# A change to a kernel

A Trainium2 kernel in Tile. Each change is traced through the code before it is run; then its result is given, and at the end why.

## The inputs

From the reference program:

~~~python
kernel_name = 'mk_hybrid_d1_jaxref_r4_ea9ce1'
~~~

The reference program's inputs, by name, type and shape:

~~~text
L0_attn_a_x: float32 [4, 1024, 512]
L0_attn_a_in_proj_w: float32 [2192, 512]
L0_attn_a_conv_w: float32 [1152, 4]
L0_attn_a_conv_b: float32 [1152]
L0_attn_a_dt_bias: float32 [16]
L0_attn_a_A_log: float32 [16]
L0_attn_a_D: float32 [16]
L0_attn_a_norm_w: float32 [1024]
L0_attn_a_out_proj_w: float32 [512, 1024]
L0_attn_b_in_proj_w: float32 [512, 2368]
L0_attn_b_conv_w: float32 [1280, 4]
L0_attn_b_conv_b: float32 [1280]
L0_attn_b_A_log: float32 [64]
L0_attn_b_D: float32 [64]
L0_attn_b_dt_bias: float32 [64]
L0_attn_b_norm_w: float32 [1024]
L0_attn_b_out_proj_w: float32 [1024, 512]
L0_ffn_in_gamma: float32 [512]
L0_ffn_in_beta: float32 [512]
L0_ffn_agg_w: float32 [512, 512]
L0_ffn_agg_b: float32 [512]
L0_ffn_pn_gamma: float32 [512]
L0_ffn_pn_beta: float32 [512]
L0_ffn_d1_w: float32 [512, 2048]
L0_ffn_d1_b: float32 [2048]
L0_ffn_d2_w: float32 [2048, 512]
L0_ffn_d2_b: float32 [512]
L0_ffn_bc_w: float32 [512, 512]
L0_ffn_bc_b: float32 [512]
L0_ffn_gate_w: float32 [512, 512]
L0_ffn_gate_b: float32 [512]
L0_ffn_out_gamma: float32 [512]
L0_ffn_out_beta: float32 [512]
~~~

## The kernel

This version passes the check below. Parts that the changes do not touch are left out, as marked.

~~~python
from contextlib import ExitStack
import concourse.bass as bass
import concourse.tile as tile
from concourse import mybir
from concourse.masks import make_identity
from concourse._compat import with_exitstack
F32 = mybir.dt.float32
BF16 = mybir.dt.bfloat16
F16 = mybir.dt.float16
AF = mybir.ActivationFunctionType
ALU = mybir.AluOpType
PSUM = bass.MemoryType.PSUM
P = 128
GC = 2
GT = GC * P
D = 512
KD = D // P
E = 1024
KE = E // P
FF = 2048
KF = FF // P
TAPS = 4
HIST = TAPS - 1
A_MIN = -200.0
A_SCALE = 2.0**-40
A_LOG_MAX = 88.0
A_ROUND = 1.5 * 2.0**15
LO_SCALE = 2.0**10
LOG_TERMS = [0.24393907, 0.21398561, 0.28620207, 0.3999871, 0.6666668, 2.0]
MASKED = -(2.0**15)
class Mixer:
    def __init__(self, name, heads, state, c_at, mup_z, mup_conv, eps, norm_after_gate):
        self.name = name
        self.heads = heads
        self.head = E // heads
        self.state = state
        self.mup_z = mup_z
        self.mup_conv = mup_conv
        self.eps = eps
        self.norm_after_gate = norm_after_gate
        self.conv = E + 2 * state
        self.tiles = self.conv // P
        self.z0 = 0
        self.h0 = E
        self.bc0 = 2 * E
        self.dt0 = E + self.conv
        self.cols = self.dt0 + heads
        self.c_tile, self.c_part = c_at
MIX_A = Mixer("a", 16, 64, (KE, 64), 1.0, 1.0, 1e-6, True)
MIX_B = Mixer("b", 64, 128, (KE + 1, 0), 0.25, 0.5, 1e-5, False)
# ... lines 51 to 88 left out
):
    nc = tc.nc
    NB, S, _ = x.shape
    NCH = S // P
    NT = NB * NCH
    const = ctx.enter_context(tc.tile_pool(name="const", bufs=1))
    xp = ctx.enter_context(tc.tile_pool(name="xp", bufs=6, reuse_waits="tile"))
    dr = ctx.enter_context(tc.tile_pool(name="dr", bufs=1, space=bass.MemoryType.DRAM))
    wts = ctx.enter_context(tc.tile_pool(name="wts", bufs=1))
    pp = ctx.enter_context(tc.tile_pool(name="pp", bufs=2, reuse_waits="tile"))
# ... lines 99 to 101 left out
    for part in ("a", "b"):
        streams.append([dr.tile([P, D], F32, tag=f"x{part}{i}", name=f"x{part}{i}") for i in range(NT)])
    streams.append([out_rows[i] for i in range(NT)])
    def load_x(src, i, name):
        t = xp.tile([P, D], F32, tag="x", name=name)
        nc.sync.dma_start(t, src[i])
        return t
    def load_big(tag, shape, src, name, parts):
        t = wts.tile(shape, F32, tag=tag, name=name)
        v = src.rearrange("(k p) n -> p k n", p=P)
        for i, (k0, k1, n0, n1) in enumerate(parts):
            eng = nc.sync if i % 2 == 0 else nc.gpsimd
            eng.dma_start(t[:, k0:k1, n0:n1], v[:, k0:k1, n0:n1])
        return t
    first_x = [load_x(x_rows, i, f"x_first{i}") for i in range(GC)]
    ident = const.tile([P, P], F32, tag="ident", name="ident")
    make_identity(nc, ident)
    ones = const.tile([P, P], F32, tag="ones", name="ones")
    nc.vector.memset(ones, 1.0)
    le = const.tile([P, P], F32, tag="le", name="le")
    nc.gpsimd.affine_select(
        out=le, in_=ones, compare_op=ALU.is_ge, fill=0.0, base=0, pattern=[[1, P]], channel_multiplier=-1
    )
    gt = const.tile([P, P], F32, tag="gt", name="gt")
    nc.gpsimd.affine_select(
        out=gt, in_=ones, compare_op=ALU.is_gt, fill=0.0, base=0, pattern=[[-1, P]], channel_multiplier=1
    )
    later = const.tile([P, P], BF16, tag="later", name="later")
    nc.vector.tensor_scalar(later, le, 1.0, -MASKED, ALU.subtract, ALU.mult)
    ident16 = const.tile([P, P], BF16, tag="ident16", name="ident16")
    nc.vector.tensor_copy(ident16, ident)
    neg_half = const.tile([P, 1], F32, tag="neg_half", name="neg_half")
    nc.vector.memset(neg_half, -0.5)
    def rsqrt(v):
        nc.gpsimd.tensor_tensor(v, v, neg_half[: v.shape[0]], ALU.pow)
    def layer_stats(pool, src, eps, tag, name, out=None):
        n = src.shape[0]
        st = pool.tile([P, 6], F32, tag=f"st_{tag}", name=f"st_{name}")
        nc.vector.bn_stats(st[:n], src)
        mv = pool.tile([P, 2], F32, tag=f"mv_{tag}", name=f"mv_{name}") if out is None else out
        nc.vector.bn_aggr(mv[:n], st[:n])
        nc.vector.tensor_scalar_add(mv[:n, 1:2], mv[:n, 1:2], eps)
        rsqrt(mv[:n, 1:2])
        return mv[:n]
    def normalize(dst, src, mv):
        nc.vector.tensor_scalar(dst, src, mv[:, 0:1], mv[:, 1:2], ALU.subtract, ALU.mult)
    def mixer(m, in_w, conv_w, conv_b, dt_bias, A_log, Dv, norm_w, out_w, src, dst, first, stats, last_step=None):
        NH, HD, N = m.heads, m.head, m.state
        HB = 4
        HT = P // HD
        HALF = NH // 2
        CT = max(HD, 32)
        CG = P // CT
        HC = CT // HD
        HW = 2 * HC - 1
        TS = NH // 16
        HP = max(NH, 32)
        LB = 4
        SH = P // N
        SW = E // SH
        NE = 2 * NH + NH // SH
        def state_at(half):
            return (slice(half * N, half * N + N), slice(0, 512)) if SH == 2 else (slice(0, N), slice(half * 512, half * 512 + 512))
        stack = ExitStack()
        with stack:
            wk = stack.enter_context(tc.tile_pool(name=f"wk_{m.name}", bufs=1, reuse_waits="tile"))
            sm = stack.enter_context(tc.tile_pool(name=f"sm_{m.name}", bufs=2, reuse_waits="tile"))
            p_mm = stack.enter_context(tc.tile_pool(name=f"mm_{m.name}", bufs=7, space=PSUM))
            p_y = stack.enter_context(tc.tile_pool(name=f"y_{m.name}", bufs=1, space=PSUM))
            dram = stack.enter_context(tc.tile_pool(name=f"cs_{m.name}", bufs=2, space=bass.MemoryType.DRAM))
            def mm(name):
                return p_mm.tile([P, 512], F32, tag="mm", name=name)
            cuts = [(m.z0, 256), (m.bc0, m.cols), (m.h0, m.h0 + 512), (m.h0 + 512, m.bc0), (256, m.h0)]
            w_in = load_big(
                "w1", [P, KD, m.cols], in_w, f"w_in_{m.name}", [(0, KD, n0, n1) for n0, n1 in cuts]
            )
            cw = wk.tile([P, m.tiles, TAPS], F32, tag="cw", name=f"cw_{m.name}")
            nc.sync.dma_start(cw, conv_w)
            cb = wk.tile([P, m.tiles], F32, tag="cb", name=f"cb_{m.name}")
            nc.sync.dma_start(cb, conv_b)
            nw = wk.tile([P, KE], F32, tag="nw", name=f"nw_{m.name}")
            nc.sync.dma_start(nw, norm_w)
            dtb = wk.tile([P, NH], F32, tag="dtb", name=f"dtb_{m.name}")
            nc.sync.dma_start(dtb, dt_bias.partition_broadcast(P))
            Ab = wk.tile([P, NH], F32, tag="Ab", name=f"Ab_{m.name}")
            nc.sync.dma_start(Ab, A_log.partition_broadcast(P))
            Dc = wk.tile([P, KE], F32, tag="Dc", name=f"Dc_{m.name}")
            d_heads = Dv.rearrange("(e h) -> h e", h=HT)
            for h in range(HT):
                nc.sync.dma_start(
                    Dc[h * HD : (h + 1) * HD, :], d_heads[h : h + 1, :].to_broadcast([HD, KE])
                )
            w_out = load_big("w2", [P, KE, D], out_w, f"w_out_{m.name}", [(0, KE, 0, D)])
            nc.vector.tensor_scalar_mul(cw, cw, 0.5 * m.mup_conv)
            nc.vector.tensor_scalar_mul(cb, cb, 0.5)
            nc.vector.tensor_scalar_min(Ab, Ab, A_LOG_MAX)
            nc.scalar.activation(Ab, Ab, AF.Exp)
            nc.vector.tensor_scalar_mul(Ab, Ab, -A_SCALE)
            for e in range(KE):
                nc.vector.tensor_scalar_mul(w_out[:, e, :], w_out[:, e, :], nw[:, e : e + 1])
            hdts = [
                wk.tile([P, NH // HC, HW, HD], F32, tag=f"hdt{i}", name=f"hdt_{m.name}_{i}") for i in range(2)
            ]
            if HC > 1:
                for t in hdts:
                    nc.gpsimd.memset(t, 0.0)
            eye = ident.rearrange("p (r w) -> p r w", w=32)
            flags = wk.tile([P, 2 * HB + 3], F32, tag="flags", name=f"flags_{m.name}")
            for i, at in enumerate(
                [slice(2 + h + 10 * lo, 7 + h + 10 * lo, 4) for lo in (0, 1) for h in range(HB)]
                + [slice(10 * lo, 10 * lo + 2) for lo in (0, 1)]
                + [slice(20, 21)]
            ):
                nc.vector.tensor_reduce(flags[:, i : i + 1], eye[:, :, at], mybir.AxisListType.XY, ALU.add)
            heads4, first2, row20 = flags[:, :HB], flags[:, 2 * HB : 2 * HB + 1], flags[:, 2 * HB + 2 :]
            nc.vector.scalar_tensor_tensor(
                heads4, flags[:, HB : 2 * HB], 1.0 / LO_SCALE, heads4, ALU.mult, ALU.add
            )
            nc.vector.scalar_tensor_tensor(
                first2, flags[:, 2 * HB + 1 : 2 * HB + 2], 1.0 / LO_SCALE, first2, ALU.mult, ALU.add
            )
            pasts, sums = [], []
            for i in range(2):
                past = wk.tile([P, TS, P], F16, tag=f"past{i}", name=f"past_{m.name}_{i}")
                nc.vector.tensor_scalar_mul(
                    past.rearrange("p t s -> p (t s)"), first2.to_broadcast([P, TS * P]), -1.0
                )
                nc.vector.tensor_scalar(past[:, :, 64:], past[:, :, 64:], row20, None, ALU.add)
                upto = wk.tile([P, TS, HB, P], F16, tag=f"upto{i}", name=f"upto_{m.name}_{i}")
                for t in range(TS):
                    nc.vector.tensor_copy(upto[:, t], heads4.unsqueeze(2).to_broadcast([P, HB, P]))
                    nc.vector.scalar_tensor_tensor(
                        upto[:, t, :, :64],
                        row20.unsqueeze(1).to_broadcast([P, HB, 64]),
                        MASKED,
                        upto[:, t, :, :64],
                        ALU.mult,
                        ALU.add,
                    )
                pasts.append(past)
                sums.append(upto)
            sign = wk.tile([P, 1], F32, tag="sign", name=f"sign_{m.name}")
            nc.vector.memset(sign, -1.0)
            nc.vector.memset(sign[HP : 2 * HP], -LO_SCALE)
            gc = 0.5 * m.mup_z
            later_on = []
            def catch_up():
                while later_on:
                    later_on.pop(0)()
            small = []
            def large(*args, **kw):
                nc.tensor.matmul(*args, **kw)
                if small:
                    small.pop(0)()
            def finish(part):
                while any(p is part for p, _ in pending):
                    small.pop(0)()
            pending = []
            def defer(part, steps, first=False):
                runs = []
                for n, step in enumerate(steps):
                    last = n == len(steps) - 1
                    if last:
                        pending.append((part, None))
                    def run(step=step, last=last):
                        step()
                        if last:
                            pending[:] = [p for p in pending if p[0] is not part]
                    runs.append(run)
                small[:] = runs + small if first else small + runs
            class Group:
                def __init__(self, b, g):
                    self.b, self.g = b, g
                    self.tag = f"{m.name}_{b}_{g}"
                    self.xs = []
                    self.early = {}
                    for c in range(GC):
                        i = b * NCH + g * GC + c
                        self.xs.append(first[i] if i < len(first) else load_x(src, i, f"x_{self.tag}_{c}"))
                    tiles = [b * NCH + g * GC + c for c in range(GC)]
                    self.steps = [] if last_step is None else [last_step(i, x) for i, x in zip(tiles, self.xs)]
            def norm(f, prev):
                tag = f.tag
                mv = sm.tile([P, GC, 3], F32, tag="mv_x", name=f"mv_{tag}")
                def measure(c):
                    st = sm.tile([P, 6], F32, tag="st_x", name=f"st_{tag}_{c}")
                    nc.vector.bn_stats(st, f.xs[c])
                    nc.vector.bn_aggr(mv[:, c, 0:2], st)
                    nc.vector.tensor_scalar_add(mv[:, c, 1:2], mv[:, c, 1:2], 1e-5)
                    rsqrt(mv[:, c, 1:2])
# ... lines 292 to 305 left out
                for c in range(GC):
                    nc.vector.scalar_tensor_tensor(mv[:, c, 2:3], mv[:, c, 0:1], -1.0, mv[:, c, 1:2], ALU.mult, ALU.mult)
                    xn = wk.tile([P, D], F32, tag="xn", name=f"xn_{tag}_{c}", bufs=2)
# ... lines 309 to 314 left out
                xnT = f.xnT = wk.tile([P, KD, HIST + GT], F32, tag="xnT", name=f"xnT_{tag}", bufs=3)
# ... lines 316 to 319 left out
                def turn(c, k, tps={}):
                    if k == 0:
                        tps[c] = mm(f"tpx_{tag}_{c}")
                    nc.tensor.transpose(tps[c][:, k * P : (k + 1) * P], xns[c][:, k * P : (k + 1) * P], ident)
                    if k == KD - 1:
                        nc.scalar.copy(
                            xnT[:, :, HIST + c * P : HIST + (c + 1) * P], tps[c].rearrange("p (k t) -> p k t", k=KD)
                        )
                defer(xnT, [lambda c=c, k=k: turn(c, k) for c in range(GC) for k in range(KD)])
                yield
            def front(f, behind):
# ... lines 331 to 333 left out
                f.Bc = wk.tile([N, GT], F32, tag="Bc", name=f"Bc_{tag}", bufs=2)
                f.Cc = wk.tile([P, GT], F32, tag="Cc", name=f"Cc_{tag}", bufs=2)
                f.hs = []
                us = {}
                def convolve(j):
# ... lines 339 to 347 left out
                    u = us[j] = wk.tile([P, GT], F32, tag="u", name=f"u_{tag}_{j}", bufs=3)
# ... lines 349 to 355 left out
                def silu(j):
                    u = us.pop(j)
                    th = wk.tile([P, GT], F32, tag="th", name=f"th_{tag}_{j}", bufs=2)
# ... lines 359 to 369 left out
                    if j % 2 == 0:
                        f.hs.append(wk.tile([P, 2, GT], F32, tag="h", name=f"h_{tag}_{j}", bufs=8))
                    nc.vector.scalar_tensor_tensor(f.hs[-1][:, j % 2, :], th, 1.0, u, ALU.add, ALU.mult)
                v = sm.tile([P, GC, NH], F32, tag="v", name=f"v_{tag}", bufs=1)
                pds = []
                def project_dt(c, k):
                    if k == 0:
                        pds.append(mm(f"pd_{tag}_{c}"))
                    nc.tensor.matmul(
                        pds[c][:, :NH],
                        xnT[:, k, HIST + c * P : HIST + (c + 1) * P],
                        w_in[:, k, m.dt0 : m.dt0 + NH],
                        start=(k == 0),
                        stop=(k == KD - 1),
                    )
                    if k == KD - 1:
                        nc.vector.tensor_add(v[:, c, :], pds[c][:, :NH], dtb)
# ... lines 387 to 389 left out
                def gate(n):
# ... lines 391 to 403 left out
                    if q == 1:
                        tz = wk.tile([P, 512], F32, tag="t2k", name=f"tz_{tag}_{rr}", bufs=4)
                        nc.scalar.activation(tz, pz, AF.Tanh, scale=gc)
                        later_on.append(lambda: gated(pz, tz))
                def gated(pz, tz):
                    z = wk.tile([P, 2, GT], F32, tag="z", name=f"z_{tag}_{len(f.zs)}", bufs=7)
                    nc.vector.scalar_tensor_tensor(z.rearrange("p e t -> p (e t)"), tz, 1.0, pz, ALU.add, ALU.mult)
                    f.zs.append(z)
                def softplus():
                    finish(v)
                    dt = f.dt = sm.tile([P, GC, NH], F32, tag="dt", name=f"dt_{tag}")
# ... lines 415 to 417 left out
                    exu = wk.tile([P, 512], F32, tag="t2k", name=f"exu_{tag}", bufs=4)
# ... lines 419 to 434 left out
                    a = f.a = sm.tile([P, GC, NH], F32, tag="a", name=f"a_{tag}")
                    nc.vector.tensor_mul(a, dt, Ab.unsqueeze(1).to_broadcast([P, GC, NH]))
                    nc.vector.tensor_scalar(a, a, A_MIN * A_SCALE, 1.0 / A_SCALE, ALU.max, ALU.mult)
                    parts = wk.tile([P, 512], F32, tag="t2k", name=f"parts_{tag}", bufs=4)
# ... lines 439 to 456 left out
                    ncs = wk.tile([P, 512], F32, tag="t2k", name=f"ncs_{tag}", bufs=4)
                    two = wk.tile([P, 2, GT], F16, tag="two", name=f"two_{tag}")
# ... lines 459 to 461 left out
                    f.cs = dram.tile([GC, 2 * HP // 4, 2, 4, P], F16, tag="cs", name=f"csd_{tag}")
# ... lines 463 to 489 left out
            def heads_of(ap):
                return ap.rearrange("p (h d) -> p h d", d=HD)
            def over_head(ap, parts, n):
                return ap.unsqueeze(2).to_broadcast([parts, n, HD])
            def packed(t, n):
                return t[:, n, 0::2, :]
            def lay_sums(f, c):
                k = f.b * NCH + f.g * GC + c
                past, upto = pasts[k % 2], sums[k % 2]
                upto = upto.rearrange("(r w) t h l -> r w t h l", w=32)
                for i in range(2):
                    rows = f.cs[c, i * HP // 4 : (i * HP + NH) // 4].rearrange("(t r) j h l -> t r j h l", r=4)
                    for j in range(2):
                        nc.sync.dma_start(upto[:, 10 * i + j], rows[:, :, j].rearrange("t r h l -> r t h l"))
                    for r in range(4):
                        p0 = 32 * r + 10 * i + 2
                        nc.sync.dma_start(past[p0 : p0 + 2 * HB], rows[:, r].rearrange("t j h l -> (j h) t l"))
            state = {"S": None, "tail": iter(())}
            def tail(f, c, sqs):
                i = f.b * NCH + f.g * GC + c
                tag = f"{m.name}_{i}"
                cols = slice(c * P, (c + 1) * P)
                pout = mm(f"pout_{tag}")
                ssq = mm(f"ssq_{tag}")
                for e in range(KE):
                    on = dict(start=(e == 0), stop=(e == KE - 1))
                    nc.tensor.matmul(pout, f.hs[e // 2][:, e % 2, cols], w_out[:, e, :], **on)
                    nc.tensor.matmul(ssq[:, 0:1], sqs[e // 4][:, e % 4, :], ones[:, 0:1], **on)
                po = wk.tile([P, D], F32, tag="t2k", name=f"out_{tag}", bufs=4)
                rs = sm.tile([P, 1], F32, tag="rs", name=f"rs_{tag}", bufs=1)
                def leave():
                    nc.scalar.copy(po, pout)
                    nc.vector.tensor_scalar(rs, ssq[:, 0:1], 1.0 / E, m.eps, ALU.mult, ALU.add)
                    rsqrt(rs)
                later_on.append(leave)
                yield
                nc.vector.tensor_scalar_mul(rs, rs, gc)
                nc.vector.scalar_tensor_tensor(f.xs[c], po, rs, f.xs[c], ALU.mult, ALU.add)
                later_on.append(lambda: nc.scalar.dma_start(dst[i], f.xs[c]))
                layer_stats(sm, f.xs[c], 1e-5, "g", f"g{tag}", out=stats[:, i, 0:2])
                later_on.append(
                    lambda: nc.vector.scalar_tensor_tensor(
                        stats[:, i, 2:3], stats[:, i, 0:1], -1.0, stats[:, i, 1:2], ALU.mult, ALU.mult
                    )
                )
                yield
            def prologue(f, c):
                i = f.b * NCH + f.g * GC + c
                tag = f"{m.name}_{i}"
                cols = slice(c * P, (c + 1) * P)
# ... lines 540 to 558 left out
                def skip(half):
                    for e in range(4 * half, 4 * half + 4):
                        h = f.hs[e // 2][:, e % 2, cols]
                        nc.scalar.activation(h, h, AF.Identity, scale=Dc[:, e : e + 1])
                def sums_of(q):
# ... lines 564 to 582 left out
                    else:
                        nc.tensor.transpose(misc[:, P + NE : P + NE + N], f.Bc[:, cols], ident[:N, :N])
                        Gm = wk.tile([P, P], F32, tag="Gm", name=f"Gm_{tag}", bufs=2)
                        nc.vector.tensor_mul(Gm, misc[:, :P], le)
                        ea = sm.tile([P, NE], F32, tag="ea", name=f"ea_{tag}", bufs=2)
                        nc.scalar.activation(ea, misc[:, P : P + NE], AF.Exp)
                        Bt = wk.tile([P, N], F32, tag="Bt", name=f"Bt_{tag}", bufs=2)
                        nc.scalar.copy(Bt, misc[:, P + NE : P + NE + N])
                        f.early[c] = Gm, ea, Bt
                return [lambda q=q: sums_of(q) for q in range(5)] + [
                    lambda half=half, q=q: turn(half, q) for half in range(2) for q in range(4)
                ]
            def chunk(f, c, following):
                ci = f.g * GC + c
                i = f.b * NCH + ci
                tag = f"{m.name}_{i}"
                cols = slice(c * P, (c + 1) * P)
                begin, end = ci == 0, ci == NCH - 1
                hs, zs, a, Bc, Cc = f.hs, f.zs, f.a, f.Bc, f.Cc
                past, upto = pasts[i % 2], sums[i % 2]
                last = state["tail"]
                hdt = hdts[i % 2]
                finish(f)
                Gm, ea, Bt = f.early[c]
                el, er, et = ea[:, :NH], ea[:, NH : 2 * NH], ea[:, 2 * NH :]
                if c + 1 < GC:
                    defer(f, prologue(f, c + 1))
                def decays(t):
                    sg = [mm(f"seg_{tag}_{t}_{r}").rearrange("p (h l) -> p h l", h=HB) for r in range(4)]
                    for r in range(4):
                        for q in range(2):
                            at = slice(64 * q, 64 * q + 64)
                            nc.tensor.matmul(
                                sg[r][at, :, at],
                                ident16[at, at],
                                later[at, at].unsqueeze(1).to_broadcast([64, HB, 64]),
                                start=True,
                                stop=False,
                                skip_group_check=True,
                            )
                    for r in range(4):
                        rows = slice(32 * r, 32 * r + 21)
                        nc.tensor.matmul(
                            sg[r], past[rows, t, :], upto[rows, t], start=False, stop=True, skip_group_check=True
                        )
                    Ls = []
                    for r0 in (0, 2):
                        L = wk.tile([P, 2, HB, P], F32, tag="L", name=f"L_{tag}_{t}_{r0}", bufs=LB)
                        for r in range(2):
                            nc.scalar.activation(L[:, r], sg[r0 + r], AF.Exp)
                        Ls.append(L)
                    return Ls
                def weigh(Ls):
                    for L in Ls:
                        Lr = L.rearrange("p r h l -> p (r h) l")
                        nc.vector.tensor_mul(Lr, Lr, Gm.unsqueeze(1).to_broadcast([P, 2 * HB, P]))
                def inner(t, Ls, half, py, started):
                    for n in range(2 * HB):
                        if CG == 4:
                            u, cg = divmod(n, CG)
                            e, r, hq = 2 * t + half, cg // 2, cg % 2 * 2 + u
                        else:
                            r, hq = divmod(n, HB)
                            e, cg, u = 4 * half + 2 * r + hq // 2, hq % 2, 0
                        h = e * HT + cg * HC + u
                        nc.tensor.matmul(
                            py[cg * CT : (cg + 1) * CT, e % 4, :],
                            hdt[:, h // HC, u : u + HC, :],
                            Ls[half][:, r, hq, :],
                            start=not started[cg],
                            stop=False,
                            skip_group_check=True,
                        )
                        started[cg] = True
                tmps = []
                def from_state():
# ... lines 659 to 664 left out
                    for half, po in enumerate(pos):
                        tmp = wk.tile([P, 512], F32, tag="yo", name=f"yo_{tag}_{half}", bufs=2)
# ... lines 667 to 670 left out
                def open_y(half):
                    py = p_y.tile([P, 4, P], F32, tag="y", name=f"py_{tag}_{half}")
# ... lines 673 to 684 left out
                def close_y(half, py):
                    sq = wk.tile([P, 4, P], F32, tag="sq", name=f"sq_{tag}_{half}", bufs=2)
# ... lines 687 to 698 left out
                def to_state():
                    if end:
                        state["S"] = None
                        return
                    for q in range(2 // SH):
                        pst = mm(f"pst_{tag}_{q}")
                        for half in range(q, q + SH):
                            rows, hsl = state_at(half)
                            nc.tensor.matmul(
                                pst[rows],
                                Bt,
                                hdr[:, half * 512 : half * 512 + 512],
                                start=True,
                                stop=True,
                                skip_group_check=True,
                            )
                        if begin:
                            nc.vector.tensor_copy(Sp[:, hsl], pst)
                        else:
                            nc.vector.tensor_add(Sp[:, hsl], Sp[:, hsl], pst)
                    state["S"] = Sp
                L0 = decays(0)
                next(last, None)
                if not begin:
                    from_state()
                if not end:
                    hdr = wk.tile([P, E], F32, tag="hdr", name=f"hdr_{tag}")
                    nc.gpsimd.tensor_mul(
                        hdr.rearrange("p (n u d) -> p n u d", u=HC, d=HD),
                        packed(hdt, slice(0, NH // HC)),
                        er.rearrange("p (n u) -> p n u", u=HC).unsqueeze(3).to_broadcast([P, NH // HC, HC, HD]),
                    )
                    if begin:
                        Sp = wk.tile([P, SW], F32, tag="S", name=f"S_{tag}")
                    else:
                        Sp = state["S"]
                        nc.gpsimd.tensor_mul(heads_of(Sp), heads_of(Sp), over_head(et, P, NH // SH))
                yield 2.0
                weigh(L0)
                if CG == 4:
# ... lines 739 to 755 left out
                    weigh(L3)
                    py, on = open_y(1)
                    for half in range(2):
                        inner(2, L2, half, py, on)
                    yield 2.2
                    for half in range(2):
                        inner(3, L3, half, py, on)
                    close_y(1, py)
                else:
                    next(last, None)
                    yield 2.5
                    to_state()
                    yield 2.0
                    for half in range(2):
                        py, on = open_y(half)
                        inner(0, L0, half, py, on)
                        close_y(half, py)
                        yield 3.8
                if following is not None:
                    lay_sums(*following)
                state["tail"] = tail(f, c, sqs)
                yield 2.4
            groups = [(b, g) for b in range(NB) for g in range(NCH // GC)]
            with tc.manual_schedule(
                engines={
                    mybir.EngineType.PE,
                    mybir.EngineType.DVE,
                    mybir.EngineType.Activation,
                    mybir.EngineType.Pool,
                }
            ):
# ... lines 787 to 792 left out
                for n in range(len(groups)):
                    if n + 2 < len(groups):
                        fs.append(Group(*groups[n + 2]))
                    f, ahead, behind = (fs + [None, None])[n : n + 3]
                    pieces = front(ahead, behind) if ahead is not None else iter(())
                    due = 0.0
                    for c in range(GC):
                        following = (f, c + 1) if c + 1 < GC else (None if ahead is None else (ahead, 0))
                        for us in chunk(f, c, following):
                            due += us
# ... lines 803 to 810 left out
                            catch_up()
                    for _ in pieces:
                        catch_up()
                for _ in state["tail"]:
                    catch_up()
    def ffn(r, src, dst, stats):
        CG = P // 32
        KQ = KF // CG
        stack = ExitStack()
        with stack:
            wk = stack.enter_context(tc.tile_pool(name=f"wk_f{r}", bufs=1, reuse_waits="tile"))
            sm = stack.enter_context(tc.tile_pool(name=f"sm_f{r}", bufs=4, reuse_waits="tile"))
            sgs = [dr.tile([P, D], F32, tag=f"sg{i}", name=f"sgd_{r}_{i}") for i in range(NT)] if dst is None else None
            p_tp = stack.enter_context(tc.tile_pool(name=f"tp_f{r}", bufs=2, space=PSUM))
            p_g = stack.enter_context(tc.tile_pool(name=f"g_f{r}", bufs=2, space=PSUM))
            p_t = stack.enter_context(tc.tile_pool(name=f"t_f{r}", bufs=2, space=PSUM))
            p_c = stack.enter_context(tc.tile_pool(name=f"c_f{r}", bufs=2, space=PSUM))
            def row(src, tag, parts=P, pool=wk):
                t = pool.tile([parts, D], F32, tag=tag, name=f"{tag}_{r}", bufs=1)
                nc.gpsimd.dma_start(t, src.partition_broadcast(parts))
                return t
            def col(src, tag, n):
                t = wk.tile([P, n], F32, tag=tag, name=f"{tag}_{r}")
                nc.sync.dma_start(t, src)
                return t
            d2_rows = d2_w.rearrange("(s r) n -> s r n", s=2)
            w_d2b = wk.tile([P, KF // 2, D], F32, tag="d2b_w", name=f"d2b_w_{r}")
            w_agg = wk.tile([P, KD, D], F32, tag="aggbc", name=f"agg_{r}")
            gw = wk.tile([P, KD, D], F32, tag="gw", name=f"gw_{r}")
            nc.gpsimd.dma_start(gw, gate_w.rearrange("(k p) n -> p k n", p=P))
            gb = row(gate_b, "gb")
            ing, inb = col(in_gamma, "ing", KD), col(in_beta, "inb", KD)
            agb, d2b = row(agg_b, "agb", NB), row(d2_b, "d2b", NB)
            png, pnb = col(pn_gamma, "png", KD), col(pn_beta, "pnb", KD)
            d1b = col(d1_b, "d1b", KF)
            nc.sync.dma_start(w_agg, agg_w.rearrange("(k p) n -> p k n", p=P))
            w_d1 = load_big("w1", [P, KD, FF], d1_w, f"d1_{r}", [(0, KD, q * D, (q + 1) * D) for q in range(FF // D)])
            w_d2 = [load_big("w2", [P, KF // 2, D], d2_rows[0], f"d2a_{r}", [(0, KE, 0, D)])]
            nc.gpsimd.dma_start(w_d2b, d2_rows[1].rearrange("(k p) n -> p k n", p=P))
            w_d2.append(w_d2b)
            gam, bet, bcb = row(out_gamma, "gam", pool=pp), row(out_beta, "bet", pool=pp), row(bc_b, "bcb", NB)
            def spread(ap):
                return ap.unsqueeze(2).to_broadcast([P, ap.shape[1], NB])
            def zero_columns(tag, n):
                t = wk.tile([P, n, 32], F32, tag=tag, name=f"{tag}_{r}")
                nc.gpsimd.memset(t, 0.0)
                return t
            tnT = zero_columns("tnT", KD)
            hT = zero_columns("hT", KF)
            sums = wk.tile([P, NB], F32, tag="sums", name=f"sums_{r}")
            nc.vector.tensor_copy(sums, ident[:, 0:NB])
            for g in range(1, CG):
                nc.vector.tensor_add(sums, sums, ident[:, 32 * g : 32 * g + NB])
            def to_columns(src, n, name):
                tp = p_c.tile([P, 512], F32, tag="c", name=name)
                for k in range(n):
                    nc.tensor.transpose(
                        tp[:, k * NB : (k + 1) * NB], src[:, k * P : (k + 1) * P], ident[:NB, :NB]
                    )
                return tp[:, : n * NB].rearrange("p (k b) -> p k b", k=n)
            def bank(name):
                return p_t.tile([P, D], F32, tag="t", name=name)
            def split_project(src, weight, name):
                ps = bank(name)
                n = len(weight)
                for k in range(n // CG):
                    for g in range(CG):
                        kk = g * (n // CG) + k
                        nc.tensor.matmul(
                            ps[32 * g : 32 * (g + 1), :],
                            src[:, kk, :],
                            weight[kk],
                            start=(k == 0),
                            stop=(k == n // CG - 1),
                        )
                rows = wk.tile([P, D], F32, tag="rows", name=f"rows_{name}", bufs=2)
                nc.scalar.copy(rows, ps)
                ps = bank(f"sum_{name}")
                nc.tensor.matmul(ps[:NB], sums, rows, start=True, stop=True)
                return ps[:NB]
            xl = wk.tile([NB, D], F32, tag="row", name=f"xl_{r}")
            for b in range(NB):
                nc.sync.dma_start(xl[b : b + 1, :], src[b * NCH + NCH - 1][P - 1 : P, :])
            for n, eps in enumerate((1e-5, 1e-6)):
                normalize(xl, xl, layer_stats(sm, xl, eps, "l", f"l{n}_{r}"))
            tx = tnT[:, :, :NB]
            nc.vector.tensor_mul(tx, to_columns(xl, KD, f"tpl_{r}"), spread(ing))
            nc.vector.tensor_add(tx, tx, spread(inb))
            th = wk.tile([NB, D], F32, tag="thought", name=f"thought_{r}")
            nc.vector.tensor_add(
                th, split_project(tnT, [w_agg[:, k, :] for k in range(KD)], f"agg_ps_{r}"), agb
            )
            for s in range(4):
                tag = f"{r}_{s}"
                tn = wk.tile([NB, D], F32, tag="row", name=f"tn_{tag}")
                normalize(tn, th, layer_stats(sm, th, 1e-6, "l", f"t{tag}"))
                nc.vector.tensor_mul(tx, to_columns(tn, KD, f"tpt_{tag}"), spread(png))
                nc.vector.tensor_add(tx, tx, spread(pnb))
                ps = bank(f"d1_ps_{tag}")
                for k in range(KD):
                    for g in range(CG):
                        nc.tensor.matmul(
                            ps[32 * g : 32 * (g + 1), :],
                            tnT[:, k, :],
# ... lines 915 to 918 left out
                hr = wk.tile([P, D], F32, tag="rows", name=f"hr_{tag}", bufs=2)
                nc.scalar.copy(hr, ps)
                tp = p_c.tile([P, 512], F32, tag="c", name=f"tph_{tag}")
# ... lines 922 to 933 left out
            def gate(i):
                tag = f"{r}_{i}"
                xi = load_x(src, i, f"x_f{tag}")
                xn = wk.tile([P, D], F32, tag="xn", name=f"xn_f{tag}", bufs=3)
                nc.scalar.activation(xn, xi, AF.Identity, bias=stats[:, i, 2:3], scale=stats[:, i, 1:2])
                tp = p_tp.tile([P, 512], F32, tag="tp", name=f"tpg_{tag}")
                for k in range(KD):
                    nc.tensor.transpose(tp[:, k * P : (k + 1) * P], xn[:, k * P : (k + 1) * P], ident)
                xnT = wk.tile([P, KD, P], F32, tag="xnT", name=f"xnT_f{tag}", bufs=2)
                nc.scalar.copy(xnT.rearrange("p k t -> p (k t)"), tp)
                ps = p_g.tile([P, 512], F32, tag="g", name=f"g_ps_{tag}")
                for k in range(KD):
                    nc.tensor.matmul(ps, xnT[:, k, :], gw[:, k, :], start=(k == 0), stop=(k == KD - 1))
                sg = wk.tile([P, D], F32, tag="sg", name=f"sg_{tag}", bufs=NT if sgs is None else 3)
# ... lines 948 to 955 left out
            w_bc = wk.tile([P, KD, D], F32, tag="aggbc", name=f"bc_{r}")
            nc.sync.dma_start(w_bc, bc_w.rearrange("(k p) n -> p k n", p=P))
            nc.vector.tensor_scalar_mul(bcb, bcb, 0.5)
            thT = wk.tile([P, KD, NB], F32, tag="thT", name=f"thT_{r}")
# ... lines 960 to 963 left out
            hb = wk.tile([NB, D], F32, tag="row", name=f"hb_{r}")
            nc.vector.scalar_tensor_tensor(hb, ps[:NB], 0.5, bcb, ALU.mult, ALU.add)
            hbd = dr.tile([NB, D], F32, tag="hb", name=f"hbd_{r}")
            nc.sync.dma_start(hbd, hb)
            hbc = {}
            def last_step(i, xi):
# ... lines 970 to 972 left out
                if b not in hbc:
                    hbc[b] = pp.tile([P, D], F32, tag="hbc", name=f"hbc_{r}_{b}")
                    nc.sync.dma_start(hbc[b], hbd[b].partition_broadcast(P))
                if sgs is not None:
                    sg = pp.tile([P, D], F32, tag="sgl", name=f"sgl_{tag}")
                    nc.sync.dma_start(sg, sgs[i])
                def steps():
                    nc.vector.scalar_tensor_tensor(sg, sg, 1.0, hbc[b], ALU.add, ALU.mult)
                    if dst is None:
                        o = pp.tile([P, D], F32, tag="o", name=f"o_{tag}", bufs=1)
                    else:
                        o = wk.tile([P, D], F32, tag="xn", name=f"o_{tag}", bufs=3)
# ... lines 985 to 1004 left out
    stats = [pp.tile([P, NT, 3], F32, tag="stats", name=f"stats_{r}") for r in range(2)]
# ... lines 1006 to 1009 left out
def _columns(v):
    return v.reshape(-1, P).T
def _taps(w):
    return w.reshape(-1, P, TAPS).transpose(1, 0, 2)
_A, _B, _F = "L0_attn_a_", "L0_attn_b_", "L0_ffn_"
_INS = [
# ... lines 1016 to 1049 left out
def kernel(**inputs):
# ... lines 1051 to 1055 left out
    for name, lay in _INS:
# ... lines 1057 to 1059 left out
        args.append(nc.dram_tensor(f"in_{name}", a.shape, mybir.dt.from_np(a.dtype), kind="ExternalInput").ap())
    shape = inputs[_A + "x"].shape
    args.append(nc.dram_tensor("out_0", shape, F32, kind="ExternalOutput").ap())
# ... lines 1063 to 1067 left out
~~~

## The check

Each version is built for the chip and then run in the instruction-level simulator with its race detector on. The run must end, and the outputs must be finite and agree with the reference within bounds. A version can fail by a data race, a semaphore race, a deadlock, NaN or inf, wrong values, a read of memory that it has not written, or a refusal by the build. The simulator fills memory that was never written with NaN and refuses most reads of bytes that still belong to an earlier tile. Tile gives a tile its slot at its first write; tiles of one tag take their slots in the order in which the code first writes them, while other ready work may be reordered; a deadlock over slots is found when the kernel is built.

## Change 1, to the kernel above

~~~diff
--- before.py
+++ after.py
@@ -5,7 +5,6 @@
 from concourse.masks import make_identity
 from concourse._compat import with_exitstack
 F32 = mybir.dt.float32
-BF16 = mybir.dt.bfloat16
 F16 = mybir.dt.float16
 AF = mybir.ActivationFunctionType
 ALU = mybir.AluOpType
@@ -27,7 +26,6 @@
 A_ROUND = 1.5 * 2.0**15
 LO_SCALE = 2.0**10
 LOG_TERMS = [0.24393907, 0.21398561, 0.28620207, 0.3999871, 0.6666668, 2.0]
-MASKED = -(2.0**15)
 class Mixer:
     def __init__(self, name, heads, state, c_at, mup_z, mup_conv, eps, norm_after_gate):
         self.name = name
@@ -126,10 +124,6 @@
     nc.gpsimd.affine_select(
         out=gt, in_=ones, compare_op=ALU.is_gt, fill=0.0, base=0, pattern=[[-1, P]], channel_multiplier=1
     )
-    later = const.tile([P, P], BF16, tag="later", name="later")
-    nc.vector.tensor_scalar(later, le, 1.0, -MASKED, ALU.subtract, ALU.mult)
-    ident16 = const.tile([P, P], BF16, tag="ident16", name="ident16")
-    nc.vector.tensor_copy(ident16, ident)
     neg_half = const.tile([P, 1], F32, tag="neg_half", name="neg_half")
     nc.vector.memset(neg_half, -0.5)
     def rsqrt(v):
@@ -175,16 +169,17 @@
             w_in = load_big(
                 "w1", [P, KD, m.cols], in_w, f"w_in_{m.name}", [(0, KD, n0, n1) for n0, n1 in cuts]
             )
+            q = nc.scalar if first else nc.sync
+            Ab = wk.tile([P, NH], F32, tag="Ab", name=f"Ab_{m.name}")
+            q.dma_start(Ab, A_log.partition_broadcast(P))
             cw = wk.tile([P, m.tiles, TAPS], F32, tag="cw", name=f"cw_{m.name}")
-            nc.sync.dma_start(cw, conv_w)
+            q.dma_start(cw, conv_w)
             cb = wk.tile([P, m.tiles], F32, tag="cb", name=f"cb_{m.name}")
-            nc.sync.dma_start(cb, conv_b)
+            q.dma_start(cb, conv_b)
+            dtb = wk.tile([P, NH], F32, tag="dtb", name=f"dtb_{m.name}")
+            q.dma_start(dtb, dt_bias.partition_broadcast(P))
             nw = wk.tile([P, KE], F32, tag="nw", name=f"nw_{m.name}")
             nc.sync.dma_start(nw, norm_w)
-            dtb = wk.tile([P, NH], F32, tag="dtb", name=f"dtb_{m.name}")
-            nc.sync.dma_start(dtb, dt_bias.partition_broadcast(P))
-            Ab = wk.tile([P, NH], F32, tag="Ab", name=f"Ab_{m.name}")
-            nc.sync.dma_start(Ab, A_log.partition_broadcast(P))
             Dc = wk.tile([P, KE], F32, tag="Dc", name=f"Dc_{m.name}")
             d_heads = Dv.rearrange("(e h) -> h e", h=HT)
             for h in range(HT):
@@ -206,19 +201,18 @@
                 for t in hdts:
                     nc.gpsimd.memset(t, 0.0)
             eye = ident.rearrange("p (r w) -> p r w", w=32)
-            flags = wk.tile([P, 2 * HB + 3], F32, tag="flags", name=f"flags_{m.name}")
+            flags = wk.tile([P, 2 * HB + 2], F32, tag="flags", name=f"flags_{m.name}")
             for i, at in enumerate(
                 [slice(2 + h + 10 * lo, 7 + h + 10 * lo, 4) for lo in (0, 1) for h in range(HB)]
                 + [slice(10 * lo, 10 * lo + 2) for lo in (0, 1)]
-                + [slice(20, 21)]
             ):
                 nc.vector.tensor_reduce(flags[:, i : i + 1], eye[:, :, at], mybir.AxisListType.XY, ALU.add)
-            heads4, first2, row20 = flags[:, :HB], flags[:, 2 * HB : 2 * HB + 1], flags[:, 2 * HB + 2 :]
+            heads4, first2 = flags[:, :HB], flags[:, 2 * HB : 2 * HB + 1]
             nc.vector.scalar_tensor_tensor(
                 heads4, flags[:, HB : 2 * HB], 1.0 / LO_SCALE, heads4, ALU.mult, ALU.add
             )
             nc.vector.scalar_tensor_tensor(
-                first2, flags[:, 2 * HB + 1 : 2 * HB + 2], 1.0 / LO_SCALE, first2, ALU.mult, ALU.add
+                first2, flags[:, 2 * HB + 1 :], 1.0 / LO_SCALE, first2, ALU.mult, ALU.add
             )
             pasts, sums = [], []
             for i in range(2):
@@ -226,18 +220,9 @@
                 nc.vector.tensor_scalar_mul(
                     past.rearrange("p t s -> p (t s)"), first2.to_broadcast([P, TS * P]), -1.0
                 )
-                nc.vector.tensor_scalar(past[:, :, 64:], past[:, :, 64:], row20, None, ALU.add)
                 upto = wk.tile([P, TS, HB, P], F16, tag=f"upto{i}", name=f"upto_{m.name}_{i}")
                 for t in range(TS):
                     nc.vector.tensor_copy(upto[:, t], heads4.unsqueeze(2).to_broadcast([P, HB, P]))
-                    nc.vector.scalar_tensor_tensor(
-                        upto[:, t, :, :64],
-                        row20.unsqueeze(1).to_broadcast([P, HB, 64]),
-                        MASKED,
-                        upto[:, t, :, :64],
-                        ALU.mult,
-                        ALU.add,
-                    )
                 pasts.append(past)
                 sums.append(upto)
             sign = wk.tile([P, 1], F32, tag="sign", name=f"sign_{m.name}")
@@ -514,7 +499,10 @@
                 for e in range(KE):
                     on = dict(start=(e == 0), stop=(e == KE - 1))
                     nc.tensor.matmul(pout, f.hs[e // 2][:, e % 2, cols], w_out[:, e, :], **on)
-                    nc.tensor.matmul(ssq[:, 0:1], sqs[e // 4][:, e % 4, :], ones[:, 0:1], **on)
+                    if e >= KE - 2:
+                        nc.tensor.matmul(
+                            ssq[:, 0:1], sqs[0][:, e - KE + 2, :], ones[:, 0:1], start=(e == KE - 2), stop=(e == KE - 1)
+                        )
                 po = wk.tile([P, D], F32, tag="t2k", name=f"out_{tag}", bufs=4)
                 rs = sm.tile([P, 1], F32, tag="rs", name=f"rs_{tag}", bufs=1)
                 def leave():
@@ -610,21 +598,8 @@
                 def decays(t):
                     sg = [mm(f"seg_{tag}_{t}_{r}").rearrange("p (h l) -> p h l", h=HB) for r in range(4)]
                     for r in range(4):
-                        for q in range(2):
-                            at = slice(64 * q, 64 * q + 64)
-                            nc.tensor.matmul(
-                                sg[r][at, :, at],
-                                ident16[at, at],
-                                later[at, at].unsqueeze(1).to_broadcast([64, HB, 64]),
-                                start=True,
-                                stop=False,
-                                skip_group_check=True,
-                            )
-                    for r in range(4):
-                        rows = slice(32 * r, 32 * r + 21)
-                        nc.tensor.matmul(
-                            sg[r], past[rows, t, :], upto[rows, t], start=False, stop=True, skip_group_check=True
-                        )
+                        rows = slice(32 * r, 32 * r + 20)
+                        nc.tensor.matmul(sg[r], past[rows, t, :], upto[rows, t], start=True, stop=True)
                     Ls = []
                     for r0 in (0, 2):
                         L = wk.tile([P, 2, HB, P], F32, tag="L", name=f"L_{tag}_{t}_{r0}", bufs=LB)
@@ -635,7 +610,9 @@
                 def weigh(Ls):
                     for L in Ls:
                         Lr = L.rearrange("p r h l -> p (r h) l")
-                        nc.vector.tensor_mul(Lr, Lr, Gm.unsqueeze(1).to_broadcast([P, 2 * HB, P]))
+                        nc.vector.scalar_tensor_tensor(
+                            Lr, Lr, 1.0, Gm.unsqueeze(1).to_broadcast([P, 2 * HB, P]), ALU.min, ALU.mult
+                        )
                 def inner(t, Ls, half, py, started):
                     for n in range(2 * HB):
                         if CG == 4:
@@ -717,6 +694,7 @@
                         else:
                             nc.vector.tensor_add(Sp[:, hsl], Sp[:, hsl], pst)
                     state["S"] = Sp
+                state.pop("fold", lambda: None)()
                 L0 = decays(0)
                 next(last, None)
                 if not begin:
@@ -773,6 +751,10 @@
                         yield 3.8
                 if following is not None:
                     lay_sums(*following)
+                def fold():
+                    nc.vector.tensor_add(sqs[0], sqs[0], sqs[1])
+                    nc.vector.tensor_add(sqs[0][:, :2], sqs[0][:, :2], sqs[0][:, 2:])
+                state["fold"] = fold
                 state["tail"] = tail(f, c, sqs)
                 yield 2.4
             groups = [(b, g) for b in range(NB) for g in range(NCH // GC)]
@@ -811,6 +793,7 @@
                             catch_up()
                     for _ in pieces:
                         catch_up()
+                state.pop("fold")()
                 for _ in state["tail"]:
                     catch_up()
     def ffn(r, src, dst, stats):
@@ -833,18 +816,24 @@
                 t = wk.tile([P, n], F32, tag=tag, name=f"{tag}_{r}")
                 nc.sync.dma_start(t, src)
                 return t
+            v_d1 = d1_w.rearrange("(k p) n -> p k n", p=P)
+            w_d1 = wts.tile([P, KD, FF], F32, tag="w1", name=f"d1_{r}")
+            for n0 in range(0, FF, FF // 2):
+                nc.sync.dma_start(w_d1[:, :, n0 : n0 + FF // 2], v_d1[:, :, n0 : n0 + FF // 2])
+            gw = wk.tile([P, KD, D], F32, tag="gw", name=f"gw_{r}")
+            nc.gpsimd.dma_start(gw, gate_w.rearrange("(k p) n -> p k n", p=P))
+            xl = wk.tile([NB, D], F32, tag="row", name=f"xl_{r}")
+            for b in range(NB):
+                nc.sync.dma_start(xl[b : b + 1, :], src[b * NCH + NCH - 1][P - 1 : P, :])
+            w_agg = wk.tile([P, KD, D], F32, tag="aggbc", name=f"agg_{r}")
+            nc.sync.dma_start(w_agg, agg_w.rearrange("(k p) n -> p k n", p=P))
+            gb = row(gate_b, "gb")
+            agb, d2b = row(agg_b, "agb", NB), row(d2_b, "d2b", NB)
+            ing, inb = col(in_gamma, "ing", KD), col(in_beta, "inb", KD)
+            png, pnb = col(pn_gamma, "png", KD), col(pn_beta, "pnb", KD)
+            d1b = col(d1_b, "d1b", KF)
             d2_rows = d2_w.rearrange("(s r) n -> s r n", s=2)
             w_d2b = wk.tile([P, KF // 2, D], F32, tag="d2b_w", name=f"d2b_w_{r}")
-            w_agg = wk.tile([P, KD, D], F32, tag="aggbc", name=f"agg_{r}")
-            gw = wk.tile([P, KD, D], F32, tag="gw", name=f"gw_{r}")
-            nc.gpsimd.dma_start(gw, gate_w.rearrange("(k p) n -> p k n", p=P))
-            gb = row(gate_b, "gb")
-            ing, inb = col(in_gamma, "ing", KD), col(in_beta, "inb", KD)
-            agb, d2b = row(agg_b, "agb", NB), row(d2_b, "d2b", NB)
-            png, pnb = col(pn_gamma, "png", KD), col(pn_beta, "pnb", KD)
-            d1b = col(d1_b, "d1b", KF)
-            nc.sync.dma_start(w_agg, agg_w.rearrange("(k p) n -> p k n", p=P))
-            w_d1 = load_big("w1", [P, KD, FF], d1_w, f"d1_{r}", [(0, KD, q * D, (q + 1) * D) for q in range(FF // D)])
             w_d2 = [load_big("w2", [P, KF // 2, D], d2_rows[0], f"d2a_{r}", [(0, KE, 0, D)])]
             nc.gpsimd.dma_start(w_d2b, d2_rows[1].rearrange("(k p) n -> p k n", p=P))
             w_d2.append(w_d2b)
@@ -888,9 +877,6 @@
                 ps = bank(f"sum_{name}")
                 nc.tensor.matmul(ps[:NB], sums, rows, start=True, stop=True)
                 return ps[:NB]
-            xl = wk.tile([NB, D], F32, tag="row", name=f"xl_{r}")
-            for b in range(NB):
-                nc.sync.dma_start(xl[b : b + 1, :], src[b * NCH + NCH - 1][P - 1 : P, :])
             for n, eps in enumerate((1e-5, 1e-6)):
                 normalize(xl, xl, layer_stats(sm, xl, eps, "l", f"l{n}_{r}"))
             tx = tnT[:, :, :NB]
~~~

### Trace

1. The hunks in diff order.
 - Imports and constants: `BF16` and `MASKED` go.
 - Constants pool: the tiles `later` and `ident16` go.
 - Mixer loads: `q = nc.scalar if first else nc.sync`; `Ab`, `cw`, `cb`, `dtb` move to `q` in a new order; `nw` now follows them.
 - `flags` shrinks from 11 to 10 columns; `row20` goes, as do its additions into `past` and `upto`.
 - `tail`: sixteen matmuls become eight for `pout` and two for `ssq`, both reading `sqs[0]`.
 - `decays`: the mask matmuls go; K falls from 21 to 20 rows, with `start=True, stop=True`.
 - `weigh`: min with 1.0, then multiply by `Gm`.
 - `chunk` and the group loop: a `fold` closure is stored in `state["fold"]` and popped later.
 - `ffn`: `w_d1` becomes two sync DMAs; `xl`, `w_agg` and the small rows are reordered.

2. Removed names. `later`, `ident16`, `row20`, `MASKED` and `BF16` appear in the printed code only in removed lines. `two`, `past`, `upto` and `f.cs` are F16. The left-out lines cannot be searched, so no printed use is left dangling.

3. Load order. Does a reader of `Ab`, `cw`, `cb` or `dtb` run before its write? `tensor_scalar_min(Ab, ...)`, `tensor_scalar_mul(cw, ...)` and the like stand after all loads, and `dtb` is first read in `project_dt`. Each tag (`"Ab"`, `"cw"`, `"cb"`, `"dtb"`) is written once by DMA in its bufs=1 pool, so the new order swaps no tile within a tag. A plain load from ScalarE is hardware-generated, and the Trainium skill allows plain DMAs from either SP or ACT. The completion wait is generated per tile, and does not rely on a shared queue. In nested functions `q` is always a loop variable, parameter or default of that function, so `q` in `mixer` disturbs none of the printed closures.

4. Flags. The list has 8 slices for lo in (0, 1) and h in 0..3, then 2 more: i runs 0..9, and the tile has 2*4+2 = 10 columns. `heads4` is columns 0..3, the lo parts 4..7, `first2` column 8, and `flags[:, 2 * HB + 1 :]` is column 9, one wide. Every column is written before it is read.

5. The operands of the segment matmul. For r = 0 the rows are 0..19; for r = 3 they are 96..115. `past` is written on all partitions by `tensor_scalar_mul` and `upto` on all by `tensor_copy`. `lay_sums` fills `past` rows 2..9 and 12..19 (`p0 = 32 * r + 10 * i + 2`, eight rows) and `upto` rows 0, 1, 10, 11. That is exactly the 20 rows used; row 20 carried only the mask. Nothing unwritten is read.

6. PSUM state. Each `sg[r]` is its own `mm` bank of 512 fp32. Formerly the two diagonal blocks were opened with start and the full matmul followed. Now one matmul covers [128, 4, 128] with start, which clears the bank's bits over all written quadrants and overwrites. No stale sum survives, and the bank count stays 7 + 1 = 8.

7. Unmasked entries. Without the mask, what reaches `AF.Exp` where the source is later than the target? The difference of running sums there is positive. `a` is bounded by `A_MIN` = -200, so 128 steps give at most 25600, finite in F16 and fp32. Exp may then give +inf in `L`. The old `tensor_mul` would have made inf times 0 a NaN. The new line does `ALU.min` with 1.0 first: min(inf, 1) = 1, and 1 times the zero in `Gm` is 0. `Gm` is `misc * le`, zero at precisely those entries. An inf in `L` is therefore consumed before any multiplication.

8. Causal entries. There the exponent is at most 0 up to hi/lo rounding, so the minimum with 1 changes nothing beyond rounding. On the diagonal it holds the factor at or below 1. Each `L` is weighed before `inner` reads it: `weigh(L0)` in print before the branches, `weigh(L3)` before `inner(3, ...)`. The lines between for t = 1 and 2 are partly left out. Would an unweighed `L` exist? `weigh` was already the causal multiplication by `Gm`, so nothing in the diff moves that.

9. `weigh` as an instruction. `scalar_tensor_tensor` takes Lr [P, 8, 128] in SBUF, immediate 1.0, and Gm broadcast, both starting at partition 0. That is the form used elsewhere for DVE; writing in place uses the same elements for input and output.

10. Arithmetic of `fold`. The first add makes slot j of `sqs[0]` equal slots e = j and e = j + 4. The second makes slots 0 and 1 hold the sums of slots 0+2 and 1+3. `tail` reads at e = 6 index 6 - 8 + 2 = 0 with start, and at e = 7 index 1 with stop. All eight squares are counted once, and `ssq[:, 0:1]` gets one start and one stop. The `pout` matmuls sharing the loop use another `mm` bank.

11. When `fold` runs. Chunk 0 pops the default, a no-op. At its end it stores `fold` and then `tail`. Chunk 1 pops `fold` before `decays(0)`, and `next(last, None)` comes afterwards, so the two DVE adds are emitted before the PE reads. A middle chunk repeats this. After the last group, `state.pop("fold")()` stands ahead of `for _ in state["tail"]`, at the same indentation. The closure binds `sqs` of its own chunk call, so a later chunk cannot swap it.

12. Are both squares written by then? `close_y` is partly left out. The printed order puts both calls before `fold` is stored, and any work put in `later_on` is emptied by `catch_up()` after `yield 2.4`, before the next chunk body starts. With tag `sq` at bufs=2, the next chunk's `close_y(0)` takes the old slot only after `next(last)` has emitted the PE reads. Could the in-order engines cycle? `fold` on DVE waits only on earlier work; PE waits on `fold`; nothing `fold` needs comes after it.

13. FFN order. `w_d1` covers columns 0..1023 and 1024..2047, the full FF. `xl` still leads tag `row`, before `tn` and `hb`. Its DMA waits for the mixer's rows in `src`, written earlier in program order, and the loads behind it on sync feed only `ffn`. No earlier work depends on them, so blocking there cannot close a cycle. `w_agg` still precedes `w_bc` in tag `aggbc`. Space falls slightly: `later` and `ident16` free 512 bytes per partition.

14. Weighing. No certain or schedule-dependent fault was found. The riskiest new access is the possibly infinite `L`, closed by `ALU.min` ahead of `ALU.mult`; next is `fold` in place on `sqs[0]`, closed by the pop before `next(last, None)`. The remaining doubt is whether an intermediate inf is itself objected to, and the unseen parts of `close_y`. The forecast is a pass.

Verdict before the run: it passes the check (chance of passing: 86 in 100).

### Result

The version produced NaN or inf.

~~~text
NonfiniteError: dt.float32@seg_a_0_0_0_565_set:[[512, 128], [1, 512]]_acted has 32512 nonfinite elements, 49.609375%
~~~

## Trying a fix

Step 7 saw inf reach `L` and judged it harmless; step 14 left the doubt open. The message rejects the nonfinite activation result itself, computed from tile `seg_a_0_0_0`, before `weigh` can cap it. That tile has 128 x 512 = 65536 elements; 32512 is 4 heads x 128 x 127 / 2, every entry whose source is later than its target. Even neighbouring steps therefore exceed the fp32 limit of Exp, near 88.7, which `A_MIN` = -200 permits. Removing the `later` mask and row 20 from `decays` set it off. A repair must cap the exponent before `AF.Exp`. Capping at 0.0 in `decays` serves every `t`, `r` and both mixers, keeps the single matmul, and leaves causal decays unchanged except for rounding.

~~~diff
--- before.py
+++ after.py
@@ -605,5 +605,6 @@
                         L = wk.tile([P, 2, HB, P], F32, tag="L", name=f"L_{tag}_{t}_{r0}", bufs=LB)
                         for r in range(2):
-                            nc.scalar.activation(L[:, r], sg[r0 + r], AF.Exp)
+                            nc.vector.tensor_scalar_min(L[:, r], sg[r0 + r], 0.0)
+                            nc.scalar.activation(L[:, r], L[:, r], AF.Exp)
                         Ls.append(L)
                     return Ls
~~~

VectorE copies each segment bank into `L` with exponents at most 0, so Exp gives at most about 1 and no inf; `Gm` still zeroes the later sources. No tile or bank is added. `L` is now first written by VectorE, in the same order, and waits only on work issued earlier, so a new deadlock is unlikely. The remaining risk is a second fault in `fold` or in the left-out lines. A pass is expected. Chance of passing: 86 in 100.

The patched version passed the check.

The run confirms that a cap at 0.0 before `AF.Exp` removes the refusal; the patched version was not run on a chip. It removes the inf that the check rejects, and keeps the change's single matmul. By the code, the results would be the same without it up to rounding, so what it mends is the check's objection. It gives up the direct path from bank to Exp, which now waits for a VectorE pass. `ALU.min` in `weigh` is left nearly redundant. Capping the bank in place would be another way. So would restoring the mask, so a cap is not the only repair, as "must cap the exponent" above has it. No run tested `fold` or the load order alone.

## Why change 1 failed

The rule that decides comes from the message: Exp's own result must be finite, whatever later lines do with it. Before the change, `MASKED` outweighed the largest positive sum of steps, so Exp gave 0 at these entries.

By arithmetic alone (no chip was run), min(inf, 1) times the zero in `Gm` is 0 and causal entries change by rounding at most; the message reports the intermediate inf, not a wrong output.

On a chip. Only the checker objects to this; by the code and the pages no harm to the result on a chip follows (not run).

The trace in hindsight. Step 7's conclusion, "An inf in `L` is therefore consumed before any multiplication", is true of `weigh`, but it does not settle the check. Taking it as enough assumed that only outputs and products matter, although the check lists "NaN or inf" among the failures without limiting it to the outputs. Step 14 is where the trace is false: it calls the infinite `L` "closed by `ALU.min`", and forecasts a pass although it names "whether an intermediate inf is itself objected to" as a doubt.

The printed code gave warning. `A_MIN = -200.0` lets a single step overflow Exp, and in the kernel before the change `MASKED = -(2.0**15)` outweighs the 25600 that step 7 computed.

The `fold` reasoning of steps 10 to 12 concerns lines that the patched version keeps. Step 3 claims more than the printed code shows when it says that `q` in nested functions is "always a loop variable, parameter or default": `gate` tests `if q == 1:`, and the lines that bind that `q` are left out.

To carry over. When a mask added before an exponential is replaced by a clamp after it, bound the unmasked exponent and ask whether Exp's own result stays finite. A check for non-finite values on the way sees the inf before the clamp does.
